# A change to a kernel

A Trainium2 kernel in raw Bass. Each change is traced through the code before it is run; then its result is given, and at the end why.

## The inputs

From the reference program:

~~~python
kernel_name = 'mk_macaron_d1_jaxref_r8_27e66d'
~~~

The reference program's inputs, by name, type and shape:

~~~text
L0_attn_x: float32 [8, 256, 256]
L0_attn_w_q: float32 [256, 256]
L0_attn_w_k: float32 [256, 256]
L0_attn_w_v: float32 [256, 256]
L0_attn_w_o: float32 [256, 256]
L0_attn_gate: float32 [1]
L0_attn_memories: float32 [4, 256, 256]
L0_attn_memory_norms: float32 [4, 256]
L0_ffn_w_gate: float32 [256, 64]
L0_ffn_w_shared_up: float32 [256, 128]
L0_ffn_w_shared_down: float32 [64, 256]
L0_ffn_w_up: float32 [64, 256, 64]
L0_ffn_w_down: float32 [64, 32, 256]
~~~

## The kernel

This version passes the check below. Parts that the changes do not touch are left out, as marked.

~~~python
from contextlib import ExitStack, contextmanager
import concourse.bass as bass
from concourse import mybir
F32 = mybir.dt.float32
BF16 = mybir.dt.bfloat16
U32 = mybir.dt.uint32
ALU = mybir.AluOpType
ACT = mybir.ActivationFunctionType
AX = mybir.AxisListType
P = 128
B, T, C = 8, 256, 256
N = B * T
NT = N // P
CC = C // P
E, H, HS = 64, 32, 64
# ... lines 16 to 25 stand in the diff
MEM = 4
CLIP = 1e-6
UNITS = 12
Q_SLOTS = (0, 0, 1, 1, 0, 2)
K_SLOTS = (0, 1, 0, 1, 2, 0)
STACK = HD * len(Q_SLOTS)
def need(eng, sem, count):
    if not (isinstance(count, int) and count <= 0):
        eng.wait_ge(sem, count)
class Own:
    def __init__(self, eng, sem):
        self.eng, self.sem, self.base, self.n = eng, sem, 0, 0
    def mark(self, ins):
        ins.then_inc(self.sem, 1)
        self.n += 1
    def settle(self):
        self.eng.wait_ge(self.sem, self.base + self.n)
    def link(self, ins):
        self.mark(ins)
        self.settle()
    @contextmanager
    def loop(self, start, end, per):
        total = self.base + self.n
        with self.eng.Fori(start, end) as i:
            self.base, self.n = i * per + (total - start * per), 0
# ... lines 51 to 57 stand in the diff
            return ctx.enter_context(nc.sbuf_tensor(name, shape, dt))
        def sem(name):
            return ctx.enter_context(nc.semaphore(name))
# ... lines 61 to 68 stand in the diff
        wsd = sb("wsd", [HS, C])
        wup = sb("wup", [P, CC, E, 2 * H])
        wdn = sb("wdn", [P, NG, C])
        X = sb("X", [P, NT, C])
        st = sb("st", [P, NT, 6])
        mean = sb("mean", [P, NT])
# ... lines 75 to 81 stand in the diff
        sh1 = sb("sh1", [P, HS])
        sh = sb("sh", [P, 2, HS])
        shT = sb("shT", [HS, 2, P])
        top8 = sb("top8", [P, 8])
# ... lines 86 to 98 stand in the diff
        hbig = [sb(f"hbig{u}", [P, EG * P]) for u in range(2)]
# ... lines 100 to 106 stand in the diff
        gt = sb("gt", [P, 4])
        mean_w = sb("mean_w", [P, P])
        causal = sb("causal", [P, 4, P], BF16)
        xn = sb("xn", [P, 2, C])
        xT2 = sb("xT2", [P, CC, T])
        qT = sb("qT", [P, CC * T])
        kT = sb("kT", [P, CC * T])
        rest = [sb(f"rest{w}", [P, CC * T]) for w in range(2)]
        part = [sb(f"part{w}", [P, 3, CC * T], BF16) for w in range(2)]
# ... lines 116 to 122 stand in the diff
        sigma = [sb(f"sigma{u}", [P, CC, T]) for u in range(2)]
        raw = sb("raw", [P, 2, MEM])
        rawc = sb("rawc", [P, 2, MEM])
# ... lines 126 to 129 left out
        memo = sb("memo", [P, 2, C])
        negmax = [sb(f"negmax{u}", [P, 4]) for u in range(2)]
        Pr = [sb(f"Pr{u}", [P, 512]) for u in range(2)]
        PT = [sb(f"PT{u}", [P, 512]) for u in range(2)]
        rl = sb("rl", [P, 2, NHEAD])
        mix = sb("mix", [P, 2, C])
        mixT = sb("mixT", [P, CC, T])
        x_loaded, w_loaded = sem("x_loaded"), sem("w_loaded")
        const_set, const_ready = sem("const_set"), sem("const_ready")
        dve_own = sem("dve_own")
# ... lines 140 to 153 stand in the diff
            sem("up_psum"), sem("eg_ready"), sem("h_ready"), sem("hT_psum"), sem("hT_ready"))
        y_psum, ya_ready, yb_ready = sem("y_psum"), sem("ya_ready"), sem("yb_ready")
        acc_set = [sem("acc_set0"), sem("acc_set1")]
        acc_done = [sem("acc_done0"), sem("acc_done1")]
        fin_loaded = [sem(f"fin_loaded{c}") for c in range(4)]
        summed, stored = sem("summed"), sem("stored")
        aw_loaded, gate_exp, gate_ready = sem("aw_loaded"), sem("gate_exp"), sem("gate_ready")
        xn2_ready, xT2_psum, xT2_ready = sem("xn2_ready"), sem("xT2_psum"), sem("xT2_ready")
        q_psum, q_ready, k_psum, k_ready, v_psum, v_ready = (
            sem("q_psum"), sem("q_ready"), sem("k_psum"), sem("k_ready"), sem("v_psum"), sem("v_ready"))
        expq_ready, sigma_ready = sem("expq_ready"), sem("sigma_ready")
        pool_own = sem("pool_own")
        thirds_ready, thirds_stored = sem("thirds_ready"), sem("thirds_stored")
        stacked = [sem("stacked0"), sem("stacked1")]
        raw_psum, raw_ready, rel_psum, rel_ready, wm_ready = (
            sem("raw_psum"), sem("raw_ready"), sem("rel_psum"), sem("rel_ready"), sem("wm_ready"))
        mem_psum, mem_used = sem("mem_psum"), sem("mem_used")
        s_psum, max_ready, p_ready, pt_psum, pt_ready, pv_done = (
            sem("s_psum"), sem("max_ready"), sem("p_ready"), sem("pt_psum"), sem("pt_ready"), sem("pv_done"))
        mix_ready, mixT_psum, mixT_ready, wo_psum, wo_used = (
            sem("mix_ready"), sem("mixT_psum"), sem("mixT_ready"), sem("wo_psum"), sem("wo_used"))
# ... lines 175 to 201 stand in the diff
                    for c in range(3):
# ... lines 203 to 229 stand in the diff
                    tiles = slice(4 * c, 4 * c + 4)
                    sp.dma_start(X[:, tiles, :], acc_t[0][:, tiles, :]).then_inc(fin_loaded[c], 16)
                    sp.dma_start(fin[:, tiles, :], acc_t[1][:, tiles, :]).then_inc(fin_loaded[c], 16)
            def stack(b, u):
                for w, (name, slots) in enumerate(((QS, Q_SLOTS), (KS, K_SLOTS))):
                    sp.wait_ge(thirds_ready, 2 * b + w + 1)
                    if u_first(b):
                        pass
                    else:
                        sp.wait_ge(stacked[u], (b - u) * (8 * 2 * len(Q_SLOTS)))
                    for k in range(3):
                        sp.dma_start(thirds[u, w, k].rearrange("(c p) t -> p c t", p=P),
                                     part[w][:, k, :].rearrange("p (c t) -> p c t", c=CC)).then_inc(thirds_stored, 16)
                    sp.wait_ge(thirds_stored, (2 * b + w + 1) * 48)
                    if not u_first(b):
                        sp.wait_ge(s_psum, (b - 1) * UNITS)
                    for s_, k in enumerate(slots):
                        sp.dma_start(name[u][HD * s_:HD * s_ + HD, :, :],
                                     thirds[u, w, k].rearrange("(h d) t -> d h t", d=HD)).then_inc(stacked[u], 16)
            def u_first(b):
                return isinstance(b, int) and b < 2
# ... lines 251 to 256 stand in the diff
                    attention_()
            for c in range(4):
                sp.wait_ge(summed, NT * (layers - 1) + 4 * c + 4)
                tiles = slice(4 * c, 4 * c + 4)
                sp.dma_start(out_t[:, tiles, :], X[:, tiles, :]).then_inc(stored, 16)
            sp.wait_ge(stored, 64)
# ... lines 263 to 269 stand in the diff
                g.memset(V[u][:], 1.0).then_inc(const_ready, 1)
# ... lines 271 to 281 stand in the diff
            pool.wait_ge(pool_own, 1)
            g.affine_select(out=causal[:], in_=causal[:], compare_op=ALU.is_ge, fill=-1e9, base=0,
                            pattern=[[0, 4], [-1, P]], channel_multiplier=1).then_inc(const_ready, 1)
# ... lines 285 to 319 stand in the diff
                    pool.wait_ge(thirds_stored, b * 96 - 48 + 48 * w)
                base = 1 + 8 * b + 4 * w
                g.tensor_copy(part[w][:, 0, :], src[:]).then_inc(pool_own, 1)
                pool.wait_ge(pool_own, base + 1)
                g.tensor_tensor(rest[w][:], src[:], part[w][:, 0, :], ALU.subtract).then_inc(pool_own, 1)
                pool.wait_ge(pool_own, base + 2)
                g.tensor_copy(part[w][:, 1, :], rest[w][:]).then_inc(pool_own, 1)
                pool.wait_ge(pool_own, base + 3)
                g.tensor_tensor(rest[w][:], rest[w][:], part[w][:, 1, :], ALU.subtract).then_inc(pool_own, 1)
                pool.wait_ge(pool_own, base + 4)
                g.tensor_copy(part[w][:, 2, :], rest[w][:]).then_inc(thirds_ready, 1)
            def attention_():
                pool.wait_ge(var_ready, 2)
                g.tensor_tensor(rstd[:], ve[:], minus_half[:], ALU.pow).then_inc(rstd_ready, 1)
# ... lines 334 to 336 left out
            for f in range(layers):
                moe(f)
                if attention and f == 0:
                    attention_()
        @block.scalar
        def _(act):
            a = nc.scalar
            def moe(f):
                def copy_xT(i, u):
                    s = 2 * i + u + NT * f
                    act.wait_ge(xT_psum, s + 1)
                    a.activation(xT[:, u, :], bank[u][:, 0:CC * P], ACT.Copy).then_inc(xT_ready, 1)
                def exp_gates(i, u):
                    s = 2 * i + u + NT * f
                    act.wait_ge(proj_ready, s + 1)
                    a.activation(en[:, u, :], bank[2 + u][:, HS:2 * HS + E], ACT.Exp, scale=-1.0).then_inc(e_ready, 1)
                def copy_shT(i, u):
                    s = 2 * i + u + NT * f
                    act.wait_ge(shT_psum, s + 1)
                    a.activation(shT[:, u, :], bank[5][0:HS, 0:P], ACT.Copy).then_inc(shT_ready, 1)
                def step(i, u, last=False):
# ... lines 358 to 363 left out
                with act.Fori(0, HALF - 1) as i:
                    step(i, 0)
                    step(i, 1)
# ... lines 367 to 372 stand in the diff
                    act.wait_ge(hT_psum, 2 * i + u + NG * f + 1)
                    a.activation(hT[u][:], bank[4][:], ACT.Copy).then_inc(hT_ready, 1)
                def exp_up(i, u):
                    act.wait_ge(up_psum, 2 * i + u + NG * f + 1)
                    v = bank[2 + u][:, 0:EG * 2 * H].rearrange("p (e h) -> p e h", e=EG)
                    a.activation(eg[u][:], v[:, :, 0:H], ACT.Exp, scale=-1.0).then_inc(eg_ready, 1)
                def copy_y(i, u):
                    act.wait_ge(y_psum, 2 * i + u + NG * f + 1)
                    if not (isinstance(i, int) and i == 0):
                        act.wait_ge(acc_done[0], i * 64 + (32 * u - 48 + ADDS * f))
                        act.wait_ge(acc_done[1], i * 64 + (32 * u - 48 + ADDS * f))
                    a.activation(ysb[u][:, 0:2, :], bank[5][:].rearrange("p (e c) -> p e c", e=2), ACT.Copy)\
                     .then_inc(ya_ready, 1)
# ... lines 386 to 411 left out
            def copy_qT(b, u):
# ... lines 413 to 415 left out
                a.activation(qT[:], bank[6][:], ACT.Copy).then_inc(q_ready, 1)
                act.wait_ge(q_ready, b + 1)
                a.activation(sigma[u][:].rearrange("p c t -> p (c t)"), qT[:], ACT.Exp).then_inc(expq_ready, 1)
            def copy_kT(b):
                act.wait_ge(k_psum, b + 1)
                need(act, thirds_ready, 2 * b)
                a.activation(kT[:], bank[6][:], ACT.Copy, scale=HD ** -0.5).then_inc(k_ready, 1)
            def copy_xT2(b):
                act.wait_ge(xT2_psum, b + 1)
                a.activation(xT2[:].rearrange("p c t -> p (c t)"), bank[7][:], ACT.Copy).then_inc(xT2_ready, 1)
# ... lines 426 to 429 left out
            def body(b, u, first=False, last=False):
                for n in range(UNITS):
# ... lines 432 to 439 left out
                    if n == 3 and not first:
                        act.wait_ge(mixT_psum, b)
                        a.activation(mixT[:].rearrange("p c t -> p (c t)"), bank[7][:], ACT.Copy).then_inc(mixT_ready, 1)
# ... lines 443 to 447 left out
            def attention_():
# ... lines 449 to 460 left out
                a.activation(mixT[:].rearrange("p c t -> p (c t)"), bank[7][:], ACT.Copy).then_inc(mixT_ready, 1)
            for f in range(layers):
                moe(f)
                if attention and f == 0:
                    attention_()
        @block.vector
        def _(dve):
            v = nc.vector
            own = Own(dve, dve_own)
            def stats(t):
                own.mark(v.bn_stats(st[:, t, :], X[:, t, :]))
            def variance():
                own.settle()
                own.mark(v.tensor_tensor(mean[:], st[:, :, 1], st[:, :, 4], ALU.add))
                own.mark(v.tensor_tensor(dev[:], st[:, :, 1], st[:, :, 4], ALU.subtract))
                own.link(v.tensor_tensor(ve[:], st[:, :, 2], st[:, :, 5], ALU.add))
                own.mark(v.tensor_scalar(mean[:], mean[:], 0.5, None, ALU.mult))
                own.mark(v.tensor_scalar(ve[:], ve[:], 1.0 / C, LN_EPS, ALU.mult, ALU.add))
                own.link(v.scalar_tensor_tensor(dev[:], dev[:], 0.25, dev[:], ALU.mult, ALU.mult))
# ... lines 480 to 499 stand in the diff
                    dve.wait_ge(e_ready, s + 1)
                    own.link(v.tensor_scalar_add(sg[:, u, 0:HS + E], en[:, u, :], 1.0))
                    own.link(v.reciprocal(sg[:, u, 0:HS + E], sg[:, u, 0:HS + E]))
                    own.mark(v.tensor_tensor(sh1[:], proj[:, HS:2 * HS], sg[:, u, 0:HS], ALU.mult))
                    own.link(v.max(top8[:], sg[:, u, HS:HS + E]))
                    v.tensor_tensor(sh[:, u, :], proj[:, 0:HS], sh1[:], ALU.mult).then_inc(sh_ready, 1)
                    own.mark(v.reduce_sum(ssum[:, 0:1], top8[:, 0:TOPK], AX.X))
                    own.link(v.memset(top8[:, TOPK:8], -1.0))
                    own.mark(v.reciprocal(ssum[:, 1:2], ssum[:, 0:1]))
                    own.link(v.match_replace(rep[:], top8[:], sg[:, u, HS:], -1.0))
# ... lines 510 to 570 stand in the diff
                def copy_y(i, u):
                    dve.wait_ge(y_psum, 2 * i + u + NG * f + 1)
                    if not (isinstance(i, int) and i == 0):
                        dve.wait_ge(acc_done[0], i * 64 + (32 * u - 32 + ADDS * f))
                        dve.wait_ge(acc_done[1], i * 64 + (32 * u - 32 + ADDS * f))
                    v.tensor_copy(ysb[u][:, 2:4, :], bank[6][:].rearrange("p (e c) -> p e c", e=2)).then_inc(yb_ready, 1)
# ... lines 577 to 585 left out
                with own.loop(1, NG // 2 - 1, 14) as i:
# ... lines 587 to 590 left out
                for c in range(4):
                    dve.wait_ge(fin_loaded[c], 32 * (f + 1))
                    with own.loop(4 * c, 4 * c + 4, 1 if f + 1 < layers else 0) as t:
                        v.tensor_tensor(X[:, t, :], X[:, t, :], fin[:, t, :], ALU.add).then_inc(summed, 1)
                        if f + 1 < layers:
                            dve.wait_ge(summed, NT * f + t + 1)
# ... lines 597 to 614 left out
            def sigmas(b, u):
# ... lines 616 to 618 left out
                v.scalar_tensor_tensor(flat, qT[:], 0.0, flat, ALU.max, ALU.add).then_inc(sigma_ready, 1)
# ... lines 620 to 622 left out
            def rels(b):
                dve.wait_ge(rel_psum, b + 1)
                own.link(v.tensor_copy(rel[:], bank[6][:, 16:16 + MEM]))
                v.tensor_reduce(wsc[:, 0:1], rel[:], AX.X, ALU.max, negate=True).then_inc(rel_ready, 1)
# ... lines 627 to 651 left out
            def finalise(b):
# ... lines 653 to 664 left out
                v.tensor_tensor(mix[:], mix[:], memo[:], ALU.add).then_inc(mix_ready, 1)
            def residual(b):
                dve.wait_ge(wo_psum, b + 1)
                x2 = X[:, bass.ds(2 * b, 2), :]
                v.tensor_tensor(x2, x2, bank[7][:].rearrange("p (t c) -> p t c", t=2), ALU.add).then_inc(wo_used, 1)
# ... lines 670 to 694 left out
            def attention_():
                dve.wait_ge(gate_exp, 1)
                own.link(v.tensor_scalar_add(gt[:, 1:2], gt[:, 1:2], 1.0))
                own.link(v.reciprocal(gt[:, 2:3], gt[:, 1:2]))
                own.link(v.tensor_scalar(gt[:, 3:4], gt[:, 2:3], -1.0, 1.0, ALU.mult, ALU.add))
# ... lines 700 to 703 left out
                with own.loop(0, B // 2 - 1, 2 * 19) as i:
# ... lines 705 to 711 left out
            for f in range(layers):
                moe(f)
                if attention and f == 0:
                    attention_()
# ... lines 716 to 729 stand in the diff
                        last = m.matmul(bank[2 + u][:, 0:2 * HS + E], xT[:, u, P * c:P * c + P], wtok[:, c, :],
# ... lines 731 to 748 stand in the diff
                shared_down(0, 0)
                with pe.Fori(0, HALF - 1) as i:
                    project(i + 1, 0)
                    turn(i, 1)
                    shared_down(i, 1)
                    project(i + 1, 1)
                    turn(i + 1, 0)
# ... lines 756 to 766 stand in the diff
                        last.then_inc(sem_, 1)
                def up(i, u):
                    gi = 2 * i + u
                    pe.wait_ge(xd0_ready, gi + NG * f + 1)
                    pe.wait_ge(xd1_ready, gi + NG * f + 1)
                    for e in range(EG):
                        for c in range(CC):
                            last = m.matmul(bank[2 + u][:, 2 * H * e:2 * H * e + 2 * H], xdT[u][:, c, P * e:P * e + P],
                                            wup[:, c, EG * gi + e, :], start=(c == 0), stop=(c == CC - 1))
                    last.then_inc(up_psum, 1)
                def turn_hidden(i, u):
                    pe.wait_ge(h_ready, 2 * i + u + NG * f + 1)
                    for e in range(EG):
                        last = m.transpose(bank[4][:, P * e:P * e + P], hbig[u][:, P * e:P * e + P], ident[:])
                    last.then_inc(hT_psum, 1)
                def down(i, u):
                    gi = 2 * i + u
                    pe.wait_ge(hT_ready, gi + NG * f + 1)
                    if f or not isinstance(i, int) or i > 0 or u > 0:
                        pe.wait_ge(ya_ready, gi + NG * f)
                        pe.wait_ge(yb_ready, gi + NG * f)
                    for e in range(EG):
                        last = m.matmul(bank[5 + e // 2][:, C * (e % 2):C * (e % 2) + C], hT[u][:, P * e:P * e + P],
                                        wdn[:, gi, :], start=True, stop=True)
                    last.then_inc(y_psum, 1)
                def estep(i, u, last=False):
                    if not last:
                        turn_rows(i + u, 1 - u)
                    turn_hidden(i, u)
# ... lines 796 to 801 stand in the diff
                with pe.Fori(0, NG // 2 - 1) as i:
                    estep(i, 1)
                    estep(i + 1, 0)
                estep(NG // 2 - 1, 1, last=True)
            def scores(b, u, n):
# ... lines 807 to 813 left out
                for i, h in enumerate(heads):
                    m.matmul(out_[:, w * i:w * i + w], QS[u][:, h, q0:q0 + P], KS[u][:, h, 0:w],
                             start=(i == 0), stop=False, skip_group_check=True)
                diag = out_[:].rearrange("p (h t) -> p h t", t=w)[:, :, w - P:w]
                m.matmul(diag, identb[:], causal[:, 0:len(heads), :], start=False, stop=True,
# ... lines 819 to 906 left out
            def body(b, u, first=False, last=False):
                for n in range(UNITS):
# ... lines 909 to 924 left out
                    if n >= 2:
                        values(b, u, n - 2)
                    elif not first:
# ... lines 928 to 934 stand in the diff
                v_job(0)
                body(0, 0, first=True)
                with pe.Fori(0, B // 2 - 1) as i:
# ... lines 938 to 945 left out
            for f in range(layers):
                moe(f)
                if attention and f == 0:
                    attention_()
def kernel(L0_attn_x, L0_attn_w_q, L0_attn_w_k, L0_attn_w_v, L0_attn_w_o, L0_attn_gate, L0_attn_memories,
# ... lines 951 to 956 left out
    arrays = {
        "x": np.asarray(L0_attn_x).reshape(N, C),
        "w_tok": chunked(np.concatenate([np.asarray(L0_ffn_w_shared_up), np.asarray(L0_ffn_w_gate)], axis=1)),
        "w_shared_down": np.asarray(L0_ffn_w_shared_down),
        "w_up": np.asarray(L0_ffn_w_up).reshape(E, CC, P, 2 * H).transpose(2, 1, 0, 3),
        "w_down": np.asarray(L0_ffn_w_down).reshape(NG, P, C).transpose(1, 0, 2),
        "w_q": chunked(np.asarray(L0_attn_w_q).T),
        "w_k": chunked(np.asarray(L0_attn_w_k).T),
        "w_v": chunked(np.asarray(L0_attn_w_v).T),
        "w_o": chunked(np.asarray(L0_attn_w_o).T),
        "memories": chunked(np.asarray(L0_attn_memories).transpose(1, 0, 2).reshape(C, MEM * C)),
        "norms": chunked(np.asarray(L0_attn_memory_norms).T),
        "gate": np.asarray(L0_attn_gate).reshape(1, 1),
    }
    arrays = {k: np.ascontiguousarray(a) for k, a in arrays.items()}
# ... lines 972 to 980 stand in the diff
~~~

## The check

Each version is built for the chip and then run in the instruction-level simulator with its race detector on. The run must end, and the outputs must be finite and agree with the reference within bounds. A version can fail by a data race, a semaphore race, a deadlock, NaN or inf, wrong values, a read of memory that it has not written, or a refusal by the build. The simulator fills memory that was never written with NaN and refuses most reads of bytes that still belong to an earlier tile. The race detector takes semaphore waits and drains, with what follows from them, as order. Queue order serves between TensorE's matmuls and transposes, except in the row-tile case below; on another engine it does not order a compute instruction's write after an earlier compute instruction's read, whatever the distance. It also counts as data races, when nothing orders them, two engines on one PSUM bank and 32-partition quadrant, reads included; two matmuls from different row tiles of one tiling mode into one bank and quadrant; and two Pool instructions in which different Q7 cores both read or both write the same 16 partitions, the cores being counted from each operand's start partition. A wait on an engine's compute instruction covers its earlier compute instructions. Most reads of SBUF or PSUM bytes last written under another tensor's name are refused, padding included.

## Change 1, to the kernel above

~~~diff
--- before.py
+++ after.py
@@ -16,10 +16,12 @@
 TOPK, CAP = 6, 128
 EG = 4
 NG = E // EG
-ROW = C + E
+META = E + 1
+ROW = C + META
+SLOTS = E * CAP
+TABLE = SLOTS + TOPK * N
+DUMP = N + P
 HALF = NT // 2
-KEY0 = 2 * N
-DUMP = N + P
 LN_EPS = 1e-5
 NHEAD = 16
 HD = C // NHEAD
@@ -51,7 +53,7 @@
             yield i
             assert self.n == per, (self.n, per)
         self.base, self.n = total + (end - start) * per, 0
-def program(nc, x_in, w_tok, w_shared_down, w_up, w_down, w_q, w_k, w_v, w_o, memories, norms, gate, thirds, out, xn_rows, acc, layers=2, attention=True):
+def program(nc, x_in, w_tok, w_shared_down, w_up, w_down, w_q, w_k, w_v, w_o, memories, norms, gate, thirds, out, table, acc, layers=2, attention=True):
     ctx = ExitStack()
     with ctx:
         def sb(name, shape, dt=F32):
@@ -61,8 +63,11 @@
         bank = [ctx.enter_context(nc.psum_tensor(f"bank{i}", [P, 512], F32)) for i in range(8)]
         ident = sb("ident", [P, P])
         identb = sb("identb", [P, P], BF16)
-        keybase = sb("keybase", [P, HALF * P])
-        dump_row = sb("dump_row", [P, 1])
+        before = sb("before", [P, P], BF16)
+        ones = sb("ones", [P, P], BF16)
+        expert_no = sb("expert_no", [P, E])
+        slot_end = sb("slot_end", [P, E])
+        over_row = sb("over_row", [P, NT * TOPK])
         zrow = sb("zrow", [P, ROW])
         minus_half = sb("minus_half", [P, NT])
         wtok = sb("wtok", [P, CC, 2 * HS + E])
@@ -75,7 +80,7 @@
         dev = sb("dev", [P, NT])
         ve = sb("ve", [P, NT])
         rstd = sb("rstd", [P, NT])
-        xnw = sb("xnw", [P, 2, ROW])
+        rows = sb("rows", [P, NT, ROW])
         xT = sb("xT", [P, 2, CC * P])
         en = sb("en", [P, 2, HS + E])
         sg = sb("sg", [P, 2, HS + E + 2])
@@ -86,13 +91,16 @@
         rep = sb("rep", [P, E + 2])
         ssum = sb("ssum", [P, 3])
         mask = sb("mask", [P, 2, E], BF16)
-        K1 = sb("K1", [P, HALF * P])
-        L1 = sb("L1", [P, CAP])
-        K2 = sb("K2", [E, 2 * CAP])
-        L2 = sb("L2", [E, CAP])
-        ikey = sb("ikey", [P, E])
+        chosen = sb("chosen", [P, E], BF16)
+        end_of = sb("end_of", [P, 2, E])
+        fits = sb("fits", [P, E])
+        key = sb("key", [P, E])
+        key8 = sb("key8", [P, 8])
+        over = sb("over", [P, TOPK])
+        slot = sb("slot", [P, NT, TOPK], U32)
         IDX = sb("IDX", [P, E], U32)
         xg = [sb(f"xg{u}", [P, EG, ROW]) for u in range(2)]
+        meta = [sb(f"meta{u}", [P, EG, META]) for u in range(2)]
         xdT_both = sb("xdT", [P, 2, CC, EG * P])
         xdT = [xdT_both[:, u] for u in range(2)]
         eg = [sb(f"eg{u}", [P, EG, H]) for u in range(2)]
@@ -100,7 +108,7 @@
         hT = [sb(f"hT{u}", [P, EG * P]) for u in range(2)]
         ysb_both = sb("ysb", [P, 2, EG, C])
         ysb = [ysb_both[:, u] for u in range(2)]
-        fin = sb("fin", [P, NT, C])
+        fin = rows[:].rearrange("p t c -> p (t c)")[:, 0:NT * C].rearrange("p (t c) -> p t c", c=C)
         wq, wk, wv, wo = (sb(n, [P, CC, C]) for n in ("wq", "wk", "wv", "wo"))
         mems = sb("mems", [P, CC, MEM * C])
         nrm = sb("nrm", [P, CC, MEM])
@@ -116,7 +124,7 @@
         def stacks(ap, count):
             flat = ap.bitcast(BF16).rearrange("p (u h t) -> p u h t", u=count, h=NHEAD)
             return [flat[0:STACK, u] for u in range(count)]
-        QS = stacks(fin[:].rearrange("p t c -> p (t c)"), 2)
+        QS = stacks(rows[:].rearrange("p t c -> p (t c)")[:, 0:NT * C], 2)
         KS = stacks(ysb_both[:].rearrange("p u e c -> p (u e c)"), 1) + \
             stacks(xdT_both[:].rearrange("p u c s -> p (u c s)"), 1)
         V = [sb(f"V{u}", [P, 2, NHEAD, HD + 1]) for u in range(2)]
@@ -140,14 +148,13 @@
         var_ready, rstd_ready = sem("var_ready"), sem("rstd_ready")
         xn_ready, xT_psum, xT_ready, proj_ready, e_ready = (
             sem("xn_ready"), sem("xT_psum"), sem("xT_ready"), sem("proj_ready"), sem("e_ready"))
-        sh_ready, mask_ready, wrow_ready = sem("sh_ready"), sem("mask_ready"), sem("wrow_ready")
-        maskT_psum, keys_done, shT_psum, shT_ready = (
-            sem("maskT_psum"), sem("keys_done"), sem("shT_psum"), sem("shT_ready"))
+        sh_ready, mask_ready, weights_ready = sem("sh_ready"), sem("mask_ready"), sem("weights_ready")
+        empty_set, table_set, ids_set = sem("empty_set"), sem("table_set"), sem("ids_set")
+        chosen_ready, slot_psum, slot_ready, shT_psum, shT_ready = (
+            sem("chosen_ready"), sem("slot_psum"), sem("slot_ready"), sem("shT_psum"), sem("shT_ready"))
         shd_psum, x_shared = sem("shd_psum"), sem("x_shared")
-        row_stored = [sem("row_stored0"), sem("row_stored1")]
-        lists_ready, listsT_psum, idx_ready = (
-            sem("lists_ready"), sem("listsT_psum"), sem("idx_ready"))
-        gathered = [sem("gathered0"), sem("gathered1")]
+        dispatched, meta_ready, idx_ready = sem("dispatched"), sem("meta_ready"), sem("idx_ready")
+        slots_loaded = [sem("slots_loaded0"), sem("slots_loaded1")]
         t0_psum, t1_psum, xd0_ready, xd1_ready = (
             sem("t0_psum"), sem("t1_psum"), sem("xd0_ready"), sem("xd1_ready"))
         up_psum, eg_ready, h_ready, hT_psum, hT_ready = (
@@ -175,27 +182,25 @@
         ZPARTS = NT // 4 + 1
         INIT = [16 * NT, 16 * ZPARTS]
         ADDS = 16 * E // 2
-        def tile_of(i, u):
-            return i + HALF * u
         block = ctx.enter_context(nc.Block())
         @block.sync
         def _(sp):
             x_t = x_in.rearrange("(t p) c -> p t c", p=P)
             out_t = out.rearrange("(t p) c -> p t c", p=P)
-            rows_t = xn_rows[0:N, :].rearrange("(t p) c -> p t c", p=P)
+            slots_t = table[0:SLOTS, :].rearrange("(e p) c -> p e c", p=P)
+            empty = zrow[:].rearrange("p (o c) -> p o c", o=1)
             acc_t = [a[0:N, :].rearrange("(t p) c -> p t c", p=P) for a in acc]
             sp.dma_start(X[:], x_t).then_inc(x_loaded, 16)
             sp.dma_start(wtok[:], w_tok).then_inc(w_loaded, 16)
             sp.dma_start(wsd[:], w_shared_down).then_inc(w_loaded, 16)
+            sp.wait_ge(empty_set, 2)
+            for c in range(8):
+                sp.dma_start(slots_t[:, 8 * c:8 * c + 8, :], empty.to_broadcast([P, 8, ROW])).then_inc(table_set, 16)
             sp.dma_start(wup[:], w_up).then_inc(w_loaded, 16)
             sp.dma_start(wdn[:], w_down).then_inc(w_loaded, 16)
             for w, src in ((wq, w_q), (wk, w_k), (wv, w_v), (wo, w_o), (mems, memories), (nrm, norms)):
                 sp.dma_start(w[:], src).then_inc(aw_loaded, 16)
             sp.dma_start(gt[:, 0:1], gate.to_broadcast([P, 1])).then_inc(aw_loaded, 16)
-            sp.wait_ge(const_set, 1)
-            for u in range(2):
-                sp.dma_start(xn_rows[N + 64 * u:N + 64 * u + 64, :], zrow[64 * u:64 * u + 64, :])\
-                  .then_inc(row_stored[u], 16)
             def moe(f):
                 if f:
                     sp.wait_ge(fin_loaded[3], 32)
@@ -203,27 +208,23 @@
                         sp.wait_ge(fin_loaded[c], 32)
                 zeros = zrow[:, 0:C].rearrange("p (o c) -> p o c", o=1)
                 for c in range(ZPARTS):
-                    rows = acc[1][4 * P * c:min(4 * P * (c + 1), DUMP), :].rearrange("(t p) c -> p t c", p=P)
-                    sp.dma_start(rows, zeros.to_broadcast(list(rows.shape))).then_inc(acc_set[1], 16)
+                    part_ = acc[1][4 * P * c:min(4 * P * (c + 1), DUMP), :].rearrange("(t p) c -> p t c", p=P)
+                    sp.dma_start(part_, zeros.to_broadcast(list(part_.shape))).then_inc(acc_set[1], 16)
                 if not f:
                     sp.dma_start(acc[0][N:DUMP, :], zrow[:, 0:C]).then_inc(w_loaded, 16)
-                def store_rows(i, u):
-                    s = 2 * i + u + NT * f
-                    sp.wait_ge(wrow_ready, s + 1)
-                    sp.dma_start(rows_t[:, tile_of(i, u), :], xnw[:, u, :]).then_inc(row_stored[u], 16)
-                def store_x(i, u):
-                    s = 2 * i + u + NT * f
-                    sp.wait_ge(x_shared, s + 1)
-                    sp.dma_start(acc_t[0][:, tile_of(i, u), :], X[:, tile_of(i, u), :]).then_inc(acc_set[0], 16)
-                store_rows(0, 0)
-                with sp.Fori(0, HALF - 1) as i:
-                    store_rows(i, 1)
-                    store_x(i, 0)
-                    store_rows(i + 1, 0)
-                    store_x(i, 1)
-                store_rows(HALF - 1, 1)
-                store_x(HALF - 1, 0)
-                store_x(HALF - 1, 1)
+                with sp.Fori(0, NT) as t:
+                    sp.wait_ge(x_shared, t + NT * f + 1)
+                    sp.dma_start(acc_t[0][:, bass.ds(t, 1), :], X[:, bass.ds(t, 1), :]).then_inc(acc_set[0], 16)
+                def load_group(i, u):
+                    sp.dma_start(xg[u][:], slots_t[:, bass.ds(EG * (2 * i + u), EG), :]).then_inc(slots_loaded[u], 16)
+                sp.wait_ge(dispatched, 16 * TOPK * NT * (f + 1))
+                load_group(0, 0)
+                load_group(0, 1)
+                with sp.Fori(1, NG // 2) as i:
+                    for u in range(2):
+                        sp.wait_ge(t1_psum, 2 * i + (u - 1 + NG * f))
+                        sp.wait_ge(meta_ready, 2 * i + (u - 1 + NG * f))
+                        load_group(i, u)
                 for r in range(2):
                     sp.wait_ge(acc_done[r], ADDS * (f + 1))
                 for c in range(4):
@@ -251,6 +252,10 @@
             def attention_():
                 for b in range(B):
                     stack(b, b % 2)
+                    if b == 1:
+                        for c in range(8):
+                            sp.dma_start(slots_t[:, 8 * c:8 * c + 8, C:],
+                                         empty[:, :, C:].to_broadcast([P, 8, META])).then_inc(table_set, 16)
             for f in range(layers):
                 moe(f)
                 if attention and f == 0:
@@ -263,7 +268,9 @@
         @block.gpsimd
         def _(pool):
             g = nc.gpsimd
-            g.memset(zrow[:], 0.0).then_inc(const_set, 1)
+            g.memset(zrow[:, 0:ROW - 1], 0.0).then_inc(empty_set, 1)
+            g.iota(zrow[:, ROW - 1:ROW], [[0, 1]], base=N, channel_multiplier=1,
+                   allow_small_or_imprecise_dtypes=True).then_inc(empty_set, 1)
             g.memset(causal[:], 0.0).then_inc(pool_own, 1)
             g.memset(mean_w[:], 1.0 / T).then_inc(const_ready, 1)
             for u in range(2):
@@ -271,11 +278,16 @@
             for m in (ident, identb, hbig[0], hbig[1]):
                 g.memset(m[:], 0.0).then_inc(const_set, 1)
             g.memset(minus_half[:], -0.5).then_inc(const_set, 1)
-            g.iota(keybase[:], [[-1, HALF * P]], base=KEY0, channel_multiplier=0,
+            g.memset(before[:], 1.0).then_inc(const_set, 1)
+            g.memset(ones[:], 1.0).then_inc(const_set, 1)
+            for m, step, base in ((expert_no, 1, 0), (slot_end, CAP, CAP)):
+                g.iota(m[:], [[step, E]], base=base, channel_multiplier=0,
+                       allow_small_or_imprecise_dtypes=True).then_inc(const_set, 1)
+            g.iota(over_row[:], [[P, NT * TOPK]], base=SLOTS + 1, channel_multiplier=1,
                    allow_small_or_imprecise_dtypes=True).then_inc(const_set, 1)
-            g.iota(dump_row[:], [[0, 1]], base=N, channel_multiplier=1,
-                   allow_small_or_imprecise_dtypes=True).then_inc(const_set, 1)
-            pool.wait_ge(const_set, 8)
+            pool.wait_ge(const_set, 10)
+            g.affine_select(out=before[:], in_=before[:], compare_op=ALU.is_gt, fill=0.0, base=0,
+                            pattern=[[1, P]], channel_multiplier=-1).then_inc(const_ready, 1)
             for m in (ident, identb):
                 g.affine_select(out=m[:], in_=m[:], compare_op=ALU.not_equal, fill=1.0, base=0,
                                 pattern=[[-1, P]], channel_multiplier=1).then_inc(const_ready, 1)
@@ -285,35 +297,33 @@
             def moe(f):
                 pool.wait_ge(var_ready, 2 * f + 1)
                 g.tensor_tensor(rstd[:], ve[:], minus_half[:], ALU.pow).then_inc(rstd_ready, 1)
-                pool.wait_ge(idx_ready, f + 1)
-                for u in range(2):
-                    pool.wait_ge(row_stored[u], 16 * (1 + HALF * (f + 1)))
+                g.iota(rows[:, :, ROW - 1], [[P, NT]], base=0, channel_multiplier=1,
+                       allow_small_or_imprecise_dtypes=True).then_inc(ids_set, 1)
+                pool.wait_ge(ids_set, f + 1)
+                pool.wait_ge(table_set, 128 * (f + 1))
+                for t in range(NT):
+                    pool.wait_ge(weights_ready, t + 1 + NT * f)
+                    pool.wait_ge(slot_ready, t + 1 + NT * f)
+                    for k in range(TOPK):
+                        g.indirect_dma_start(out=table[:, :],
+                                             out_offset=bass.IndirectOffsetOnAxis(slot[:, t, k:k + 1], 0),
+                                             in_=rows[:, t, :], in_offset=None).then_inc(dispatched, 16)
                 for r in range(2):
                     pool.wait_ge(acc_set[r], INIT[r] * (f + 1))
-                def gather(gi, e):
-                    g.indirect_dma_start(out=xg[gi % 2][:, e, :], out_offset=None, in_=xn_rows[:, :],
-                                         in_offset=bass.IndirectOffsetOnAxis(IDX[:, EG * gi + e:EG * gi + e + 1], 0))\
-                     .then_inc(gathered[gi % 2], 16)
-                def scatter(gi, e):
-                    r = e % 2
-                    if e == 0:
-                        pool.wait_ge(ya_ready, gi + NG * f + 1)
-                    if e == 2:
-                        pool.wait_ge(yb_ready, gi + NG * f + 1)
-                    if 2 * gi + e // 2 > 0:
-                        pool.wait_ge(acc_done[r], (2 * gi + e // 2) * 16 + ADDS * f)
-                    g.indirect_dma_start(out=acc[r][:, :],
-                                         out_offset=bass.IndirectOffsetOnAxis(IDX[:, EG * gi + e:EG * gi + e + 1], 0),
-                                         in_=ysb[gi % 2][:, e, :], in_offset=None, compute_op=ALU.add)\
-                     .then_inc(acc_done[r], 16)
-                for gi in range(NG + 2):
-                    if 2 <= gi < NG:
-                        pool.wait_ge(h_ready, gi - 1 + NG * f)
+                for gi in range(NG):
                     for e in range(EG):
-                        if gi < NG:
-                            gather(gi, e)
-                        if gi >= 2:
-                            scatter(gi - 2, e)
+                        r = e % 2
+                        if e == 0:
+                            pool.wait_ge(idx_ready, gi + NG * f + 1)
+                            pool.wait_ge(ya_ready, gi + NG * f + 1)
+                        if e == 2:
+                            pool.wait_ge(yb_ready, gi + NG * f + 1)
+                        if 2 * gi + e // 2 > 0:
+                            pool.wait_ge(acc_done[r], (2 * gi + e // 2) * 16 + ADDS * f)
+                        g.indirect_dma_start(out=acc[r][:, :],
+                                             out_offset=bass.IndirectOffsetOnAxis(IDX[:, EG * gi + e:EG * gi + e + 1], 0),
+                                             in_=ysb[gi % 2][:, e, :], in_offset=None, compute_op=ALU.add)\
+                         .then_inc(acc_done[r], 16)
             def thirds_of(src, ready, w, b):
                 pool.wait_ge(ready, b + 1)
                 if not (isinstance(b, int) and b == 0):
@@ -367,6 +377,10 @@
                 step(HALF - 1, 0)
                 step(HALF - 1, 1, last=True)
                 def copy_xd(i, u):
+                    act.wait_ge(slots_loaded[u], i * 16 + 16 * (NG // 2 * f + 1))
+                    if not (isinstance(i, int) and 2 * i + u < 2 and not f):
+                        act.wait_ge(h_ready, 2 * i + u + NG * f - 1)
+                    a.activation(meta[u][:], xg[u][:, :, C:ROW], ACT.Copy).then_inc(meta_ready, 1)
                     act.wait_ge(t0_psum, 2 * i + u + NG * f + 1)
                     a.activation(xdT[u][:, 0, :], bank[0][:], ACT.Copy).then_inc(xd0_ready, 1)
                 def copy_hT(i, u):
@@ -480,20 +494,19 @@
                 v.tensor_tensor(ve[:], ve[:], dev[:], ALU.add).then_inc(var_ready, 1)
             own.mark(v.memset(sg[:, 0, HS + E:], -1.0))
             own.mark(v.memset(sg[:, 1, HS + E:], -1.0))
-            dve.wait_ge(const_set, 8)
-            own.mark(v.tensor_scalar_add(keybase[E:P, :], keybase[E:P, :], -float(HALF * P)))
+            dve.wait_ge(const_set, 10)
             dve.wait_ge(x_loaded, 16)
             with own.loop(0, NT, 1) as t:
                 stats(t)
             variance()
             def moe(f):
                 dve.wait_ge(rstd_ready, 2 * f + 1 if attention else f + 1)
+                v.tensor_copy(chosen[:], expert_no[:]).then_inc(chosen_ready, 1)
                 def normalise(i, u):
-                    s = 2 * i + u + NT * f
-                    t = tile_of(i, u)
-                    dve.wait_ge(row_stored[u], 16 * (1 + HALF * f) + i * 16)
-                    v.tensor_scalar(xnw[:, u, 0:C], X[:, t, :], mean[:, bass.ds(t, 1)], rstd[:, bass.ds(t, 1)],
-                                    ALU.subtract, ALU.mult).then_inc(xn_ready, 1)
+                    t = 2 * i + u
+                    v.tensor_scalar(rows[:, bass.ds(t, 1), 0:C].rearrange("p o c -> p (o c)"),
+                                    X[:, bass.ds(t, 1), :].rearrange("p o c -> p (o c)"), mean[:, bass.ds(t, 1)],
+                                    rstd[:, bass.ds(t, 1)], ALU.subtract, ALU.mult).then_inc(xn_ready, 1)
                 def route(i, u):
                     s = 2 * i + u + NT * f
                     proj = bank[2 + u]
@@ -510,61 +523,62 @@
                     v.tensor_tensor(mask[:, u, :], rep[:, 0:E], sg[:, u, HS:HS + E], ALU.is_lt).then_inc(mask_ready, 1)
                     own.link(v.tensor_scalar(ssum[:, 2:3], ssum[:, 1:2], 0.5, None, ALU.mult))
                     dve.wait_ge(mask_ready, s + 1)
-                    v.scalar_tensor_tensor(xnw[:, u, C:ROW], sg[:, u, HS:HS + E], ssum[:, 2:3], mask[:, u, :],
-                                           ALU.mult, ALU.mult).then_inc(wrow_ready, 1)
-                def collect(i, u):
-                    s = 2 * i + u + NT * f
-                    t = tile_of(i, u)
-                    q = slice(64 * u, 64 * u + 64)
-                    dve.wait_ge(maskT_psum, s + 1)
-                    v.tensor_tensor(K1[q, bass.ds(P * i, P)], bank[4][q, 0:P], keybase[q, bass.ds(P * i, P)], ALU.mult)\
-                     .then_inc(keys_done, 1)
-                    dve.wait_ge(shd_psum, s + 1)
-                    v.scalar_tensor_tensor(X[:, t, :], bank[6 + u][:, 0:C], 0.5, X[:, t, :], ALU.mult, ALU.add)\
+                    own.mark(v.tensor_tensor(end_of[:, u, :], slot_end[:], mask[:, u, :], ALU.mult))
+                    v.scalar_tensor_tensor(rows[:, bass.ds(2 * i + u, 1), C:C + E].rearrange("p o c -> p (o c)"),
+                                           sg[:, u, HS:HS + E], ssum[:, 2:3], mask[:, u, :],
+                                           ALU.mult, ALU.mult).then_inc(weights_ready, 1)
+                def place(i, u):
+                    t = 2 * i + u
+                    s = t + NT * f
+                    at = bank[4 + 3 * u][:, 0:E]
+                    dve.wait_ge(slot_psum, s + 1)
+                    own.link(v.tensor_tensor(fits[:], at, end_of[:, u, :], ALU.is_lt))
+                    own.link(v.scalar_tensor_tensor(key[:], at, 1.0, fits[:], ALU.add, ALU.mult))
+                    v.tensor_tensor(chosen[:], chosen[:], mask[:, u, :], ALU.add).then_inc(chosen_ready, 1)
+                    own.link(v.max(key8[:], key[:]))
+                    own.link(v.scalar_tensor_tensor(over[:], key8[:, 0:TOPK], 0.0, over_row[:, bass.ds(TOPK * t, TOPK)],
+                                                    ALU.is_equal, ALU.mult))
+                    v.scalar_tensor_tensor(slot[:, bass.ds(t, 1), :].rearrange("p o k -> p (o k)"), key8[:, 0:TOPK], -1.0,
+                                           over[:], ALU.add, ALU.add).then_inc(slot_ready, 1)
+                def add_shared(i, u):
+                    t = 2 * i + u
+                    x = X[:, bass.ds(t, 1), :].rearrange("p o c -> p (o c)")
+                    dve.wait_ge(shd_psum, t + NT * f + 1)
+                    v.scalar_tensor_tensor(x, bank[6][:, C * u:C * u + C], 0.5, x, ALU.mult, ALU.add)\
                      .then_inc(x_shared, 1)
                 normalise(0, 0)
                 normalise(0, 1)
                 route(0, 0)
-                with own.loop(0, HALF - 1, 18) as i:
+                with own.loop(0, HALF - 1, 28) as i:
                     normalise(i + 1, 0)
                     route(i, 1)
-                    collect(i, 0)
+                    place(i, 0)
+                    add_shared(i, 0)
                     normalise(i + 1, 1)
                     route(i + 1, 0)
-                    collect(i, 1)
+                    place(i, 1)
+                    add_shared(i, 1)
                 route(HALF - 1, 1)
-                collect(HALF - 1, 0)
-                collect(HALF - 1, 1)
-                dve.wait_ge(keys_done, NT * (f + 1))
-                def top_keys(lists, keys):
-                    for r in range(CAP // 8):
-                        own.link(v.max(lists[:, 8 * r:8 * r + 8], keys[:]))
-                        own.link(v.match_replace(keys[:], lists[:, 8 * r:8 * r + 8], keys[:], 0.0))
-                top_keys(L1, K1)
-                own.mark(v.tensor_copy(K2[:, 0:CAP], L1[0:E, :]))
-                own.link(v.tensor_copy(K2[:, CAP:], L1[E:P, :]))
-                top_keys(L2, K2)
-                v.tensor_copy(ssum[0:1, 0:1], L2[0:1, 0:1]).then_inc(lists_ready, 1)
-                dve.wait_ge(listsT_psum, f + 1)
-                own.link(v.tensor_scalar(ikey[:], bank[7][:, 256:256 + E], -1.0, float(KEY0), ALU.mult, ALU.add))
-                v.tensor_scalar(IDX[:], ikey[:], dump_row[:, 0:1], None, ALU.min).then_inc(idx_ready, 1)
+                place(HALF - 1, 0)
+                add_shared(HALF - 1, 0)
+                place(HALF - 1, 1)
+                add_shared(HALF - 1, 1)
                 def copy_xd(i, u):
                     dve.wait_ge(t1_psum, 2 * i + u + NG * f + 1)
                     v.tensor_copy(xdT[u][:, 1, :], bank[1][:]).then_inc(xd1_ready, 1)
                 def hidden(i, u):
                     gi = 2 * i + u
+                    dve.wait_ge(meta_ready, gi + NG * f + 1)
+                    v.tensor_copy(IDX[:, bass.ds(EG * gi, EG)], meta[u][:, :, META - 1]).then_inc(idx_ready, 1)
                     up = bank[2 + u][:, 0:EG * 2 * H].rearrange("p (e h) -> p e h", e=EG)
                     dve.wait_ge(eg_ready, gi + NG * f + 1)
                     own.link(v.tensor_scalar_add(eg[u][:], eg[u][:], 1.0))
                     own.link(v.reciprocal(eg[u][:], eg[u][:]))
                     own.link(v.tensor_tensor(eg[u][:], up[:, :, 0:H], eg[u][:], ALU.mult))
                     own.link(v.tensor_tensor(eg[u][:], up[:, :, H:], eg[u][:], ALU.mult))
-                    w = xg[u][:].rearrange("p e c -> p (e c)")[:, bass.ds(EG * gi + C, EG, ROW + 1)]
-                    w = w.rearrange("p (e o) -> p e o", o=1).to_broadcast([P, EG, H])
-                    diag = hbig[u][:].rearrange("p (e q) -> p e q", e=EG)
                     for e in range(EG):
                         last = v.tensor_scalar(hbig[u][:, e * P + e * H:e * P + e * H + H], eg[u][:, e, :],
-                                               xg[u][:, e, bass.ds(EG * gi + C + e, 1)], None, ALU.mult)
+                                               meta[u][:, e, bass.ds(EG * gi + e, 1)], None, ALU.mult)
                         if e < EG - 1:
                             own.mark(last)
                     last.then_inc(h_ready, 1)
@@ -716,14 +730,16 @@
         @block.tensor
         def _(pe):
             m = nc.tensor
-            pe.wait_ge(const_ready, 2)
-            pe.wait_ge(w_loaded, 80)
+            pe.wait_ge(const_ready, 7)
+            pe.wait_ge(w_loaded, 32)
             def moe(f):
                 def project(i, u):
                     s = 2 * i + u + NT * f
                     pe.wait_ge(xn_ready, s + 1)
                     for c in range(CC):
-                        last = m.transpose(bank[u][:, P * c:P * c + P], xnw[:, u, P * c:P * c + P], ident[:])
+                        last = m.transpose(bank[u][:, P * c:P * c + P],
+                                           rows[:, bass.ds(2 * i + u, 1), P * c:P * c + P].rearrange("p o c -> p (o c)"),
+                                           ident[:])
                     last.then_inc(xT_psum, 1)
                     pe.wait_ge(xT_ready, s + 1)
                     for c in range(CC):
@@ -731,18 +747,19 @@
                                         start=(c == 0), stop=(c == CC - 1))
                     last.then_inc(proj_ready, 1)
                 def turn(i, u):
-                    s = 2 * i + u + NT * f
-                    q = slice(64 * u, 64 * u + 64)
+                    t = 2 * i + u
+                    s = t + NT * f
                     pe.wait_ge(sh_ready, s + 1)
                     pe.wait_ge(mask_ready, s + 1)
-                    if f or not isinstance(i, int) or i > 0 or u > 0:
-                        pe.wait_ge(keys_done, s)
-                    m.matmul(bank[4][q, 0:P], mask[:, u, :], identb[:], start=True, stop=True).then_inc(maskT_psum, 1)
                     m.transpose(bank[5][0:HS, 0:P], sh[:, u, :], ident[:]).then_inc(shT_psum, 1)
+                    pe.wait_ge(chosen_ready, t + ((NT + 1) * f + 1))
+                    m.matmul(bank[4 + 3 * u][:, 0:E], ones[:], chosen[:], start=True, stop=False)
+                    m.matmul(bank[4 + 3 * u][:, 0:E], before[:], mask[:, u, :], start=False, stop=True)\
+                     .then_inc(slot_psum, 1)
                 def shared_down(i, u):
                     s = 2 * i + u + NT * f
                     pe.wait_ge(shT_ready, s + 1)
-                    m.matmul(bank[6 + u][:, 0:C], shT[:, u, :], wsd[:], start=True, stop=True).then_inc(shd_psum, 1)
+                    m.matmul(bank[6][:, C * u:C * u + C], shT[:, u, :], wsd[:], start=True, stop=True).then_inc(shd_psum, 1)
                 project(0, 0)
                 project(0, 1)
                 turn(0, 0)
@@ -756,11 +773,9 @@
                     shared_down(i + 1, 0)
                 turn(HALF - 1, 1)
                 shared_down(HALF - 1, 1)
-                pe.wait_ge(lists_ready, f + 1)
-                m.transpose(bank[7][:, 256:256 + E], L2[:], ident[0:E, 0:E]).then_inc(listsT_psum, 1)
                 def turn_rows(i, u):
                     gi = 2 * i + u
-                    pe.wait_ge(gathered[u], 64 * (NG // 2 * f + 1) + i * 64)
+                    pe.wait_ge(slots_loaded[u], i * 16 + 16 * (NG // 2 * f + 1))
                     for c, sem_ in enumerate((t0_psum, t1_psum)):
                         for e in range(EG):
                             last = m.transpose(bank[c][:, P * e:P * e + P], xg[u][:, e, P * c:P * c + P], ident[:])
@@ -796,6 +811,7 @@
                     if not last:
                         up(i + u, 1 - u)
                     down(i, u)
+                pe.wait_ge(w_loaded, 80)
                 turn_rows(0, 0)
                 up(0, 0)
                 estep(0, 0)
@@ -928,7 +944,6 @@
                         values(b - 1, 1 - u, n + UNITS - 2)
             def attention_():
                 pe.wait_ge(aw_loaded, 112)
-                pe.wait_ge(const_ready, 6)
                 turn_x(0)
                 q_job(0)
                 k_job(0)
@@ -972,9 +987,9 @@
     nc = bacc.Bacc("TRN2", target_bir_lowering=False, num_devices=1)
     args = [nc.dram_tensor(k, a.shape, F32, kind="ExternalInput").ap() for k, a in arrays.items()]
     out = nc.dram_tensor("out", (N, C), F32, kind="ExternalOutput").ap()
-    xn_rows = nc.dram_tensor("xn_rows", (DUMP, ROW), F32, kind="Internal").ap()
+    table = nc.dram_tensor("table", (TABLE, ROW), F32, kind="Internal").ap()
     acc = [nc.dram_tensor(f"acc{r}", (DUMP, C), F32, kind="Internal").ap() for r in range(2)]
     thirds = nc.dram_tensor("thirds", (2, 2, 3, C, T), BF16, kind="Internal").ap()
-    program(nc, *args, thirds, out, xn_rows, acc)
+    program(nc, *args, thirds, out, table, acc)
     r = run_bass_kernel_spmd(nc, [arrays], core_ids=[0])
     return r.results[0]["out"].reshape(B, T, C)
~~~

### Trace

1. Hunks in order.
 - Constants: ROW=321, META=65, SLOTS=8192, TABLE=20480.
 - Signature: `table` replaces `xn_rows`.
 - Buffers: `before`, `ones`, `expert_no`, `slot_end`, `over_row`, `rows`, `chosen`, `end_of`, `fits`, `key`, `key8`, `over`, `slot`, `meta` come in. The key lists, `xnw` and `dump_row` go. `fin` and `QS` become views of `rows`.
 - Semaphores: `empty_set`, `table_set`, `ids_set`, `dispatched`, `meta_ready`, `slots_loaded`, `slot_psum`, `chosen_ready` and others.
 - SP: table fill, a plain store of X, group loads, and a meta reset at b == 1.
 - Pool: new constants, a scatter by slot, then the accumulate scatters.
 - ACT: copy of `meta`.
 - DVE: `place` and `add_shared`, loop count 28, IDX from `meta`.
 - PE: `w_loaded` 32 first and 80 later, slots in banks 4 and 7, shared down in bank 6 only.

2. Constant counts. `const_set` gets 4 (ident, identb, hbig) + 1 (minus_half) + 2 (before, ones) + 2 + 1 = 10, and both waiters ask 10. `const_ready` gets mean_w 1, V 2, before 1, ident and identb 2, causal 1 = 7, which is what PE asks. The two writes into `zrow` cover columns 0:320 and 320, and SP waits `empty_set` 2. These agree.

3. Slot arithmetic. `chosen` starts at e in each partition, so `ones` gives 128e. `before` keeps 1 where j - p > 0, so its matmul counts earlier rows. `at` is therefore 128e + rank. bf16 values stay at or below 63+16 = 79, which is exact. A row that fits gives key at+1. Otherwise key8 is 0 and slot = -1 + SLOTS+1+p+128(6t+k), at most 8192+12287 = 20479, inside TABLE. For t=0, t=7 and t=15 the targets are distinct. Tile order 2i+u is token order, so the earliest tokens keep their places, as the old keys did. Values hold.

4. Own count. `route` has 8 shown marks or links up to match_replace, then ssum and end_of: 10. `place` has fits, key, max and over: 4. Two of each give 28, matching `own.loop(0, HALF - 1, 28)`.

5. Do `chosen` and banks 4 and 7 close? Turn t waits `t + ((NT + 1) * f + 1)`: 1 at t=0, 2 at t=1, 16 at t=15; layer 1 starts at 18, after 17 increments. `place` increments only after two linked reads of `at`, so the next turn writes its bank after them. `place` waits `slot_psum`, so PE has finished reading `chosen` and `mask`. `sh` is also safe, because its transpose precedes the slot matmul on PE. The later `own.link(v.max(key8[:], key[:]))` covers the unlinked mask read before the next mask write.

6. `w_loaded`. SP issues wtok and wsd with +16 each, then `sp.wait_ge(empty_set, 2)`, eight table fills, then wup and wdn, again `.then_inc(w_loaded, 16)`. PE opens with `pe.wait_ge(w_loaded, 32)`. Is 32 reachable only through wtok and wsd? `empty_set` is raised by Pool's constants and says nothing about the first two transfers. The DMA engines page of the Trainium skill says that completion is not FIFO per issuing engine, and that increments of a later DMA in flight on the same semaphore can fill an earlier count. So partial counts of several can meet 32 with wtok still under way. No wait makes wup's issue follow wtok's landing, nor PE's wait. The old code asked for 80, the total of all five (wtok, wsd, wup, wdn, the acc[0] tail), so no stray increment could stand in. Here the wait is ambiguous. The second wait, 80, is a full total and closes.

7. Bank 6. `shared_down` writes `bank[6][:, C * u:C * u + C]` and `add_shared` reads the other half of the same bank. Is shared_down(0,1) after add_shared(0,0)'s read? DVE runs route(0,1), place(0,0), add_shared(0,0). PE's turn(0,1) needs sh_ready 2 and mask_ready 2 from route(0,1), and chosen_ready 2 from the middle of place(0,0). All of these precede the read. `shT_ready` 2 follows from the same turn. PE then writes columns 256:512 while DVE may be reading columns 0:256. The pair t=1, t=2 has the same hole: turn(1,0) needs route(1,0) and place(0,1), both before add_shared(0,1). Formerly the two used banks 6 and 7. The PSUM page calls any two engines on one bank and quadrant a collision, disjoint columns included. This is a second fault, a data race.

8. Dispatch. Pool waits `table_set` 128 = 8·16, then `weights_ready` and `slot_ready` per tile. 96 scatters give 1536 = 16·6·16, and SP waits that total. The ids iota is waited through `ids_set`. Layer 1 asks table_set 256, raised by the reset at b == 1. Unfilled rows keep old finite x values with zero weight and a dump index. This part closes.

9. Group loads. load_group(1,0) waits t1_psum 1 and meta_ready 1, so both PE's transposes and ACT's copy have read xg[0]. PE and ACT wait slots_loaded[0] 16 and then 32; each reload is issued after both earlier consumers. ACT rewrites `meta[u]` after h_ready gi-1, covering DVE's reads two groups back. Pool reads IDX columns after idx_ready gi+1. All ordered.

10. Space: `rows` is 16·321·4 = 20544 bytes in place of 16384 for `fin`, while `xnw`, `keybase` and `K1` free 2560+4096+4096. The sum shrinks before the small additions, and a refusal for space is unlikely. New operands are SBUF or single PSUM inputs on DVE, and Pool touches no PSUM.

11. Weighing. Two faults stand: the `w_loaded` 32 wait, which later increments can satisfy, and the bank 6 overlap. Both follow from missing order on every schedule. The first sits at the head of PE's stream and is met before any projection; the bank overlap needs the first routed tile. The report could still name the bank conflict first, since wup's increment may land late behind the table fill. The forecast is a failure, most likely a semaphore race on `w_loaded`, with the data race on bank 6 next.

Verdict before the run: it fails with a semaphore race (chance of passing: 5 in 100).

### Result

The version was refused by the build.

~~~text
AssertionError: a register-held lhsT / LDWEIGHTS address is not supported with float32 operands
  line 730, in program: @block.tensor
  line 962, in _: moe(f)
  line 768, in moe: project(i + 1, 0)
  line 740, in project: last = m.transpose(bank[u][:, P * c:P * c + P],
~~~

## Trying a fix

The build refuses a float32 stationary operand whose address is in a register. Line 768 calls `project(i + 1, 0)` inside `pe.Fori`, and line 740 transposes `rows[:, bass.ds(2 * i + u, 1), ...]`. The data is the stationary operand, and `rows` is F32. The old `xnw[:, u, ...]` was static; change 1 brought in the register offset. The calls before the loop pass constants, so only the loop fails. The other printed moe stationary operands are static. A repair must supply constant tile numbers: unrolling PE's seven iterations does so while keeping `rows`, without a staging copy. Steps 6 and 7 found two further faults behind this one: SP must wait for `w_loaded` 32 before issuing `wup`, and `shared_down` must wait for the earlier `add_shared` reads of bank 6.

~~~diff
--- before.py
+++ after.py
@@ -197,4 +197,5 @@
             for c in range(8):
                 sp.dma_start(slots_t[:, 8 * c:8 * c + 8, :], empty.to_broadcast([P, 8, ROW])).then_inc(table_set, 16)
+            sp.wait_ge(w_loaded, 32)
             sp.dma_start(wup[:], w_up).then_inc(w_loaded, 16)
             sp.dma_start(wdn[:], w_down).then_inc(w_loaded, 16)
@@ -760,4 +761,5 @@
                     s = 2 * i + u + NT * f
                     pe.wait_ge(shT_ready, s + 1)
+                    need(pe, x_shared, s)
                     m.matmul(bank[6][:, C * u:C * u + C], shT[:, u, :], wsd[:], start=True, stop=True).then_inc(shd_psum, 1)
                 project(0, 0)
@@ -765,5 +767,5 @@
                 turn(0, 0)
                 shared_down(0, 0)
-                with pe.Fori(0, HALF - 1) as i:
+                for i in range(HALF - 1):
                     project(i + 1, 0)
                     turn(i, 1)
~~~

Constant tile numbers make every `rows` address static. The `w_loaded` wait orders all later increments after the first 32. Before tile s, `x_shared` s needs only `add_shared` of tile s-1, whose route, place and shared-down inputs PE has already issued, at s=1 and s=15 alike, so no cycle forms. At s=16 the count is already owed by layer 0. The main remaining risk is an unseen fault in the scatters or in left-out lines. Chance of passing: 77 in 100.

The patched version passed the check.

The run confirms that the three edits together pass the check; the patched version was not run on a chip. The patch cures the refused operand and keeps the scatter by slot. No run tested the `w_loaded` or `x_shared` wait alone. Given up are PE's loop form, the issue of `wup` before `wtok` and `wsd` land, and the overlap on bank 6. A separate semaphore for `wtok` and `wsd` could replace the SP wait. Two sentences of the try go too far. Constant tile numbers are not the only repair: a copy at a fixed address, as `xnw` was, would also give the transpose a static operand. And only PE's addresses in `rows` became static: `normalise` and `route` on DVE still index `rows` by the loop variable.

## Why change 1 failed

The rule that decides the case stands in the build's message: with float32 operands, the lhsT address may not be held in a register. In a transpose the data takes the lhsT place, beside `ident[:]`. Before the change these lines were protected by `xnw[:, u, P * c:P * c + P]`, where `u` and `c` are Python integers. Register-held moving operands such as `wup[:, c, EG * gi + e, :]` stand in the first kernel, which passed.

On a chip. The build refuses this version, so no program exists and nothing reaches a chip.

The trace in hindsight. What step 10 states holds, but its check was too narrow. It closed the operand check with "New operands are SBUF or single PSUM inputs on DVE, and Pool touches no PSUM" and never looked at PE's SBUF operands. No step weighed the register-held tile index inside `m.transpose`, though every other lhsT in the printed `moe` loops of PE (`xT`, `shT`, `xdT[u]`, `hT[u]` and the rest) has a fixed address.

Step 11 is where the forecast went wrong: it ranked two run-time races first, but a build refusal comes before any run. The hazards of steps 6 and 7 follow from the printed waits and stay likely: the failing version never ran, and the patched version mends both in the same patch as the refusal, so no run showed either race.

To carry over. When a change moves a float32 matmul or transpose source from a fixed slot to a buffer indexed by a `Fori` variable, check whether it is the lhsT operand, since this builder refuses a register-held address there; trace the looped call apart from the integer calls before the loop.
